# A change to a kernel

A Trainium2 kernel in raw Bass. Each change is traced through the code before it is run; then its result is given, and at the end why.

## The inputs

The reference program's inputs, by name, type and shape:

~~~text
L0_attn_x: float32 [16, 512, 256]
L0_attn_w_qkv: float32 [256, 3072]
L0_attn_w_out: float32 [1024, 256]
L0_attn_q_scale: float32 [64]
L0_attn_k_scale: float32 [64]
L0_ffn_weight_int8: int8 [256, 256]
L0_ffn_weight_scale: float32 [256, 1]
L0_ffn_bias: float32 [256]
L1_attn_wq: float32 [256, 16, 64]
L1_attn_bq: float32 [16, 64]
L1_attn_wk: float32 [256, 16, 64]
L1_attn_bk: float32 [16, 64]
L1_attn_wv: float32 [256, 16, 64]
L1_attn_bv: float32 [16, 64]
L1_attn_wo: float32 [16, 64, 256]
L1_attn_bo: float32 [256]
L1_ffn_fast_b: float32 [16, 16]
L1_ffn_w_fc: float32 [1024, 256]
L1_ffn_w_proj: float32 [256, 1024]
L1_ffn_u: float32 [1024, 16]
L1_ffn_v: float32 [16, 256]
L1_ffn_gate: float32 []
~~~

## The kernel

This version passes the check below. Parts that the changes do not touch are left out, as marked.

~~~python
import itertools
import math
from contextlib import ExitStack
import numpy as np
import concourse.bass as bass
from concourse import mybir
from concourse.alu_op_type import AluOpType as ALU
F32 = mybir.dt.float32
F32R = mybir.dt.float32r
BF16 = mybir.dt.bfloat16
INT8, INT32 = (mybir.dt.int8, mybir.dt.int32)
ACT = mybir.ActivationFunctionType
# ... lines 13 to 16 left out
DC = DIM // P
# ... lines 18 to 20 left out
WS = 128
# ... lines 22 to 36 left out
def semaphores(nc, prefix, *names):
    return {name: nc.alloc_semaphore(f"{prefix}_{name}") for name in names}
# ... lines 39 to 57 left out
            last = e.bn_stats(self.bn[:, t, :], rows[:, t, :])
        if tiles[-1] == TT - 1:
            last.then_inc(g['st_dve'], 1)
            e.wait_ge(g['st_dve'], 2 * unit + 1)
            for t in range(TT):
                last = e.bn_aggr(self.mv[:, t, :], self.bn[:, t, :])
            last.then_inc(g['st_dve'], 1)
            e.wait_ge(g['st_dve'], 2 * unit + 2)
            if due(unit):
                e.wait_ge(g['shift_pool'], unit)
            e.tensor_scalar(self.minus[:, :], self.mv[:, :, 0], -1.0, None, ALU.mult)
            e.tensor_scalar(self.ve[:, :], self.mv[:, :, 1], LN_EPS, None, ALU.add).then_inc(g['var_dve'], 1)
    def rstd(self, e, unit):
        g = self.sems
        e.wait_ge(g['var_dve'], unit + 1)
        if due(unit):
            e.wait_ge(g['y_act'], unit)
        e.tensor_tensor(self.rs[:, :], self.ve[:, :], self.half[:, 0:TT], ALU.pow).then_inc(g['rstd_pool'], 1)
        e.wait_ge(g['rstd_pool'], unit + 1)
        e.tensor_tensor(self.shift[:, :], self.minus[:, :], self.rs[:, :], ALU.mult).then_inc(g['shift_pool'], 1)
    def apply(self, e, unit, rows, tiles=range(TT), done=True):
        g = self.sems
        e.wait_ge(g['shift_pool'], unit + 1)
        for t in tiles:
            last = e.activation(rows[:, t, :], rows[:, t, :], ACT.Identity, bias=self.shift[:, t:t + 1],
                scale=self.rs[:, t:t + 1])
        if done:
            last.then_inc(g['y_act'], 1)
def broadcast_rows(ap, n):
    return ap.rearrange('(a n) -> a n', a=1).to_broadcast([P, n])
def run_attention(nc, io, mem, psum):
    SC, TP, PJ, QK = (psum['sc'], psum['tp'], psum['pj'], psum['qk'])
    TPS = (TP, SC[0][0])
    g = semaphores(nc, 'att', 'x_in', 'x_keep', 'xt_pe', 'xh_act', 'xl_dve', 'pj_pe', 'sq_act', 'rot_dve',
        'rot_pool', 'raw_dve', 'ss_dve', 'rl_act', 'rn_act', 'kn_pool', 'qt_pe', 'qt_dve', 'kt_pe', 'kt_act',
        'sc_pe', 'sm_dve', 'e_act', 'rc_dve', 'exn_pool', 't_pe', 'pt_act', 'pt_dve', 'pv_pe', 'ot_act', 'op_pe',
        'op_dve', 'y_out', 'w1_act', 'w1_pool', 'scale_in', 'trig_in', 'ident_in', 'wo_in', 'trig_dve', 'zero_pool',
        'mask_pool', 'wh_act', 'wl_pool', 'wl_dve')
    norm = Norm(nc, 'ln1', mem)
    whi, wlo, xhi, xlo = (mem['whi'], mem['wlo'], mem['xhi'], mem['xlo'])
    ident, wo, qT, kT, v, ot = (mem['ident'], mem['wo'], mem['qT'], mem['kT'], mem['v'], mem['ot'])
    sm, ex, pt, nm, rs, rc = (mem['sm'], mem['ex'], mem['pt'], mem['nm'], mem['rs'], mem['rc'])
    ra, rb, qr, sq, ss, rl, rn = (mem[k] for k in ('ra', 'rb', 'qr', 'sq', 'ss', 'rl', 'rn'))
    def span(w):
        lo, hi = (max(0, w - 1), min(NW - 1, w + 1))
        return lo, hi, (hi - lo + 1) * WS
    def rows(h):
        return slice(h * DH, (h + 1) * DH)
    def pt_keys(h, k):
        lo, hi, width = span(k)
        off = (lo - k + 1) * WS
        return pt[h][:, k, off:off + width]
    def pt_window(h, w):
        lo, hi, width = span(w)
        first = lo * 3 * WS + (w - lo + 1) * WS
        return pt[h].rearrange('p k n -> p (k n)')[:, first:first + (hi - lo + 1) * 2 * WS].rearrange(
            'p (k n) -> p k n', n=2 * WS)[:, :, 0:WS]
    def blocks(bank, w):
        lo, hi, width = span(w)
        return bank[:, 0:width].rearrange('p (k n) -> p k n', n=WS)
    class Half:
        def __init__(self, b, p, u, first, last):
            self.b, self.p, self.u, self.first, self.last = (b, p, u, first, last)
            self.pair = PAIRS * b + p
            self.window, self.w = (NW * self.pair + 2 * u, 2 * u)
            self.next_window, self.next_w = (self.window + 2, 2 - 2 * u)
            self.next_par = (p + u) % 2
        def has_next(self):
            return not (self.last and (self.p, self.u) == (PAIRS - 1, 1))
        def has_pair(self, k):
            return not (self.last and self.p + k >= PAIRS or self.first and self.p + k < 0)
        def at(self, p, u):
            return (self.p, self.u) == (p, u)
    def run_halves(e, body):
        for b in range(B):
            for p in range(PAIRS):
                for u in range(2):
                    body(e, Half(b, p, u, b == 0, b == B - 1))
    PIECES = [[0], [1], [2, 3], [4, 5], [6, 7]]
    w_in = [nc.alloc_semaphore(f'att_w_in{k}') for k in range(len(PIECES))]
    w_raw = [mem['stage'][:, :], flat(mem['ot'])[:, 0:3 * HD]]
    def piece_columns(k):
        return slice(PIECES[k][0] * 3 * PW, (PIECES[k][-1] + 1) * 3 * PW)
    x_first = [nc.alloc_semaphore(f'att_x_first{k}') for k in range(2)]
    def dma_piece(e, k, c):
        e.dma_start(w_raw[c][:, piece_columns(k)], io['wqkv0'][:, c, piece_columns(k)]).then_inc(w_in[k], 16)
    def act_weights_high(e, k):
        e.wait_ge(w_in[k], 16 * DC)
        for c in range(DC):
            e.activation(whi[:, c, piece_columns(k)], w_raw[c][:, piece_columns(k)],
                ACT.Copy).then_inc(g['wh_act'], 1)
    def weights_low(e, k, c, event):
        e.wait_ge(g['wh_act'], DC * k + c + 1)
        e.tensor_tensor(wlo[:, c, piece_columns(k)], w_raw[c][:, piece_columns(k)],
            whi[:, c, piece_columns(k)].bitcast(F32), ALU.subtract).then_inc(g[event], 1)
    def pool_weights_low(e, k):
        weights_low(e, k, 0, 'wl_pool')
    def dve_weights_low(e, k):
        weights_low(e, k, 1, 'wl_dve')
    def pool_mask(e):
        e.memset(mem['mask'][:, :], 0.0).then_inc(g['zero_pool'], 1)
        e.memset(mem['half'][:, :], -0.5).then_inc(g['zero_pool'], 1)
        e.wait_ge(g['zero_pool'], 2)
        prev, nxt = (mem['mask'][:, 0:WS], mem['mask'][:, 2 * WS:3 * WS])
        e.affine_select(out=prev, in_=prev, compare_op=ALU.is_ge, fill=MASKED, base=0, pattern=[[1, WS]],
            channel_multiplier=-1).then_inc(g['mask_pool'], 1)
        e.affine_select(out=nxt, in_=nxt, compare_op=ALU.is_ge, fill=MASKED, base=0, pattern=[[-1, WS]],
            channel_multiplier=1).then_inc(g['mask_pool'], 1)
    def dve_tables(e):
        e.wait_ge(g['scale_in'], 32)
        e.wait_ge(g['trig_in'], 16)
        scales = mem['scales'][:, :, :].rearrange('p k d -> p (k d)').unsqueeze(1).to_broadcast([P, TT, 2 * DH])
        for j in range(2):
            last = e.tensor_tensor(pair_tables(mem['rot'], j), pair_tables(mem['trig'], j), scales, ALU.mult)
        last.then_inc(g['trig_dve'], 1)
        e.wait_ge(g['trig_dve'], 1)
    def pair_tables(t, j):
        return t[:, :, 2 * j:2 * j + 2, :].rearrange('p t k d -> p t (k d)')
    def rotary(t, j):
        return mem['rot'][:, t, 2 * j:2 * j + 2, :].unsqueeze(2).to_broadcast([P, 2, 2, DH])
    w1_in = [nc.alloc_semaphore(f'att_w1_in{k}') for k in range(2)]
    W1_FIRST, W1_COUNT = (8, 2 * DC * 2)
    w1_hi, w1_lo = (mem[k][:, :, :, :].rearrange('p w c n -> p (w c n)') for k in ('w1_hi', 'w1_lo'))
    w1_raw = [flat(mem['xin'])[:, k * 512:(k + 1) * 512] for k in range(2)]
    def w1_columns(k):
        return slice(k * 512, (k + 1) * 512)
    def w1_piece(at):
        k = 2 * at.p + at.u - W1_FIRST
        return k if at.last and 0 <= k < W1_COUNT else None
    def x_bank(seq, k):
        return TP if (seq, k) == (0, 1) else QK
    def pe_x(e, seq, k):
        if seq:
            e.wait_ge(g['x_in'], 16 * seq)
        else:
            e.wait_ge(x_first[k], 16)
        if (seq, k) == (0, 0):
            e.wait_ge(g['ident_in'], 16)
        for c in range(DC):
            for t in range(2):
                col = (2 * c + t) * P
                last = e.transpose(x_bank(seq, k)[:, col:col + P], mem['xin'][:, 2 * k + t, c * P:(c + 1) * P],
                    ident[:, :])
        last.then_inc(g['xt_pe'], 1)
    def pe_project(e, seq, m, p, t, c):
        if p == 0 and t % 2 == 0 and c == 0:
            e.wait_ge(g['xl_dve'], 2 * seq + 1 + t // 2)
        if c == 0 and due(TT * m + t - 1):
            e.wait_ge(g['rot_dve'], TT * m + t - 1)
        if (seq, t, c) == (0, 0, 0):
            piece = [p in pairs for pairs in PIECES].index(True)
            e.wait_ge(g['wl_pool'], piece + 1)
            e.wait_ge(g['wl_dve'], piece + 1)
        for k, (a, w) in enumerate(((xhi, whi), (xhi, wlo), (xlo, whi))):
            last = e.matmul(PJ[t % 2][:, 0:3 * PW], a[:, c, t * P:(t + 1) * P],
                w[:, c, p * 3 * PW:(p + 1) * 3 * PW], start=c == 0 and k == 0, stop=c == DC - 1 and k == 2,
                skip_group_check=True)
        if c == DC - 1:
            last.then_inc(g['pj_pe'], 1)
    def pe_q_transpose(e, n, m, par):
        e.wait_ge(g['rot_pool'], TT * m + TT)
        if due(n):
            e.wait_ge(g['ot_act'], n)
        for t in range(TT):
            last = e.transpose(QK[:, t * P:(t + 1) * P], qr[par][:, t, 0:PW], ident[:, :])
        last.then_inc(g['qt_pe'], 1)
# ... lines 224 to 270 left out
    def pe_half(e, at):
        n, p, u, i, w = (at.pair, at.p, at.u, at.window, at.w)
        seq, pair = (at.b + (p + 2) // PAIRS, (p + 2) % PAIRS)
        if u == 0 and at.has_pair(-1):
            if p == 1 and not at.first:
                e.wait_ge(g['op_dve'], 2 * at.b)
            if p == 6 and not at.last:
                e.wait_ge(g['xl_dve'], 2 * (at.b + 1) + 1)
            pe_values(e, n - 1, (p - 1) % PAIRS)
        if at.has_next():
            pe_scores(e, at.next_window, n + u, at.next_par, at.next_w)
        if at.at(0, 1) and not at.first:
            pe_out_project(e, at.b - 1, 0)
        if not at.last:
            if at.at(5, 1):
                pe_x(e, at.b + 1, 0)
            if at.at(6, 1):
                pe_x(e, at.b + 1, 1)
        if u == 0:
            if at.has_pair(1):
                pe_q_transpose(e, n, n + 1, (p + 1) % 2)
            pe_transpose_weights(e, i, w, 0, at.has_next())
            if at.has_pair(2):
                pe_project(e, seq, n + 2, pair, w, 0)
                pe_project(e, seq, n + 2, pair, w, 1)
            pe_transpose_weights(e, i, w, 1, at.has_next())
            if at.has_pair(1):
                pe_k_transpose(e, n + 1, (p + 1) % 2)
            pe_transpose_weights(e, i + 1, w + 1, 0, at.has_next())
            pe_transpose_weights(e, i + 1, w + 1, 1, at.has_next())
            if at.has_pair(2):
                pe_project(e, seq, n + 2, pair, w + 1, 0)
                pe_project(e, seq, n + 2, pair, w + 1, 1)
        elif at.at(6, 1):
            pe_transpose_weights(e, i, w, 0, at.has_next())
            pe_transpose_weights(e, i, w, 1, at.has_next())
            pe_transpose_weights(e, i + 1, w + 1, 0, at.has_next())
            if at.has_pair(2):
                pe_project(e, seq, n + 2, pair, w, 0)
                pe_project(e, seq, n + 2, pair, w, 1)
            pe_transpose_weights(e, i + 1, w + 1, 1, at.has_next())
            if at.has_pair(2):
                pe_project(e, seq, n + 2, pair, w + 1, 0)
                pe_project(e, seq, n + 2, pair, w + 1, 1)
        else:
            pe_transpose_weights(e, i, w, 0, at.has_next())
            if at.has_pair(2):
                pe_project(e, seq, n + 2, pair, w, 0)
                pe_project(e, seq, n + 2, pair, w, 1)
            pe_transpose_weights(e, i, w, 1, at.has_next())
            if at.at(0, 1) and not at.first:
                pe_out_project(e, at.b - 1, 1)
            pe_transpose_weights(e, i + 1, w + 1, 0, at.has_next())
            if at.has_pair(2):
                pe_project(e, seq, n + 2, pair, w + 1, 0)
            pe_transpose_weights(e, i + 1, w + 1, 1, at.has_next())
            if at.has_pair(2):
                pe_project(e, seq, n + 2, pair, w + 1, 1)
    def token_half(t, k):
        return t[:, :, 2 * k * P:(2 * k + 2) * P]
    def act_x(e, seq, k):
        e.wait_ge(g['xt_pe'], 2 * seq + k + 1)
        e.activation(token_half(xhi, k), x_bank(seq, k)[:, :].rearrange('p (c n) -> p c n', c=DC),
            ACT.Copy).then_inc(g['xh_act'], 1)
    def act_project(e, m, p, t):
        e.wait_ge(g['pj_pe'], TT * m + t + 1)
        e.activation(v[p % 4][:, t, :], PJ[t % 2][:, 2 * PW:3 * PW], ACT.Copy)
        e.activation(sq[:, t, :], PJ[t % 2][:, 0:2 * PW], ACT.Square).then_inc(g['sq_act'], 1)
    def act_norms(e, m, par):
        e.wait_ge(g['ss_dve'], m + 1)
        e.activation(rl[:, :], ss[:, 1, :], ACT.Ln).then_inc(g['rl_act'], 1)
        e.wait_ge(g['rl_act'], m + 1)
        e.activation(rn[:, par, :], rl[:, :], ACT.Exp, scale=-0.5).then_inc(g['rn_act'], 1)
    def act_k_evacuate(e, m, par):
        e.wait_ge(g['kt_pe'], m + 1)
        e.activation(kT[par][:, :], QK[:, :], ACT.Copy).then_inc(g['kt_act'], 1)
    def act_exp(e, i, w, h):
        lo, hi, width = span(w)
        e.wait_ge(g['sm_dve'], 2 * i + h + 1)
        e.activation(ex[h][w][:, 0:width], sm[h][w % 2][:, 0:width], ACT.Exp, bias=nm[:, w, h:h + 1], scale=-1.0,
            accum_out=rs[:, w, h:h + 1]).then_inc(g['e_act'], 1)
    def act_evacuate_weights(e, i, w):
        lo, hi, width = span(w)
        e.wait_ge(g['t_pe'], 2 * i + 1)
        e.activation(pt_window(0, w), blocks(TP, w), ACT.Copy).then_inc(g['pt_act'], 1)
    def act_o_evacuate(e, n, p):
        e.wait_ge(g['pv_pe'], n + 1)
        if n == 0:
            e.wait_ge(g['wl_dve'], len(PIECES))
        e.activation(ot[:, p, :], QK[:, :], ACT.Copy).then_inc(g['ot_act'], 1)
    def act_next_weights(e, k):
        e.wait_ge(w1_in[k % 2], 16 * (k // 2 + 1))
        e.activation(w1_hi[:, w1_columns(k)], w1_raw[k % 2], ACT.Copy).then_inc(g['w1_act'], 1)
    def act_half(e, at):
        n, p, u, i, w = (at.pair, at.p, at.u, at.window, at.w)
        ahead, next_i, next_w = (at.has_next(), at.next_window, at.next_w)
        if u == 0:
            if at.has_pair(1):
                act_project(e, n + 1, (p + 1) % PAIRS, 3)
            if at.at(2, 0) and not at.first:
                norm.apply(e, at.b - 1, mem['res'])
            if at.has_pair(-1):
                act_o_evacuate(e, n - 1, (p - 1) % PAIRS)
            if at.has_pair(1):
                act_norms(e, n + 1, (p + 1) % 2)
            if ahead:
                act_exp(e, next_i, next_w, 0)
            act_evacuate_weights(e, i, w)
            if ahead:
                act_exp(e, next_i, next_w, 1)
                act_exp(e, next_i + 1, next_w + 1, 0)
            if at.has_pair(2):
                act_project(e, n + 2, (p + 2) % PAIRS, w)
            if at.has_pair(1):
                act_k_evacuate(e, n + 1, (p + 1) % 2)
            act_evacuate_weights(e, i + 1, w + 1)
            if ahead:
                act_exp(e, next_i + 1, next_w + 1, 1)
        else:
            if at.has_pair(2):
                act_project(e, n + 2, (p + 2) % PAIRS, 1)
            if not at.last:
                if at.at(5, 1):
                    act_x(e, at.b + 1, 0)
                if at.at(6, 1):
                    act_x(e, at.b + 1, 1)
            act_evacuate_weights(e, i, w)
            if ahead:
                act_exp(e, next_i, next_w, 0)
                act_exp(e, next_i, next_w, 1)
                act_exp(e, next_i + 1, next_w + 1, 0)
            act_evacuate_weights(e, i + 1, w + 1)
            if ahead:
# ... lines 404 to 409 stand in the diff
        e.wait_ge(g['xh_act'], 2 * seq + k + 1)
        e.tensor_tensor(token_half(xlo, k), x_bank(seq, k)[:, :].rearrange('p (c n) -> p c n', c=DC),
            token_half(xhi, k).bitcast(F32), ALU.subtract).then_inc(g['xl_dve'], 1)
    def dve_rotate(e, m, t):
        e.wait_ge(g['sq_act'], TT * m + t + 1)
        if due(TT * m + t - 1):
            e.wait_ge(g['rot_pool'], TT * m + t - 1)
        heads = 'p (k h d) -> p k h d'
        qk = PJ[t % 2][:, 0:2 * PW].rearrange(heads, k=2, h=2)
        e.tensor_tensor(ra[:, t % 2, :].rearrange(heads, k=2, h=2), qk, rotary(t, 0), ALU.mult)
        last = e.tensor_tensor(rb[:, t % 2, :].rearrange(heads, k=2, h=2), qk, rotary(t, 1), ALU.mult)
        last.then_inc(g['rot_dve'], 1)
    def dve_norms(e, m):
        e.wait_ge(g['sq_act'], TT * m + TT)
        e.tensor_reduce(ss[:, 0, :], sq[:, :, :].rearrange('p t (h d) -> p (t h) d', d=DH), AX.X,
            ALU.add).then_inc(g['raw_dve'], 1)
        e.wait_ge(g['raw_dve'], m + 1)
        e.tensor_scalar(ss[:, 1, :], ss[:, 0, :], NORM_FLOOR ** 2, None, ALU.max).then_inc(g['ss_dve'], 1)
    def dve_q_evacuate(e, m, par):
        e.wait_ge(g['qt_pe'], m + 1)
        e.tensor_copy(qT[par][:, :], QK[:, :]).then_inc(g['qt_dve'], 1)
    def dve_mask_max(e, i, par, w, h):
        lo, hi, width = span(w)
        off = (lo - w + 1) * WS
        e.wait_ge(g['sc_pe'], 2 * i + h + 1)
        if due(2 * i + h - 3):
            e.wait_ge(g['e_act'], 2 * i + h - 3)
        e.tensor_tensor_reduce(out=sm[h][w % 2][:, 0:width], in0=SC[w % 2][h][:, 0:width],
            in1=mem['mask'][:, off:off + width], scale=rn[:, par,
                4 * w + h:4 * w + h + 1], scalar=3e+38, op0=ALU.add,
            op1=ALU.min, accum_out=nm[:, w, h:h + 1]).then_inc(g['sm_dve'], 1)
    def dve_reciprocals(e, i, w):
        e.wait_ge(g['e_act'], 2 * i + 2)
        e.reciprocal(rc[:, w, :], rs[:, w, :]).then_inc(g['rc_dve'], 1)
    def dve_evacuate_weights(e, i, w):
        lo, hi, width = span(w)
        e.wait_ge(g['t_pe'], 2 * i + 2)
        e.tensor_copy(pt_window(1, w), blocks(TPS[1], w)).then_inc(g['pt_dve'], 1)
    def dve_residual(e, seq, k):
        e.wait_ge(g['op_pe'], 2 * seq + k + 1)
        if k == 0:
            e.wait_ge(g['x_keep'], 16 * (seq + 1))
            if due(seq):
                e.wait_ge(g['y_out'], 16 * seq)
        e.tensor_tensor(halves(mem['res'], k), QK[:, :], halves(mem['xres'], k), ALU.add).then_inc(g['op_dve'], 1)
    def dve_stats(e, seq, k):
        e.wait_ge(g['op_dve'], 2 * seq + k + 1)
        norm.stats(e, seq, mem['res'], (2 * k, 2 * k + 1))
    def dve_amax(e, seq, t):
        if t == 0:
            e.wait_ge(norm.sems['y_act'], seq + 1)
        col = TT * seq + t
        e.tensor_reduce(mem['amax'][:, col:col + 1], mem['res'][:, t, :], AX.X, ALU.max, apply_absolute_value=True)
    def dve_half(e, at):
        n, p, u, i, w = (at.pair, at.p, at.u, at.window, at.w)
        ahead, next_i, next_w, par = (at.has_next(), at.next_window, at.next_w, at.next_par)
        out = at.at(0, 1) and not at.first
        if u == 0 and at.has_pair(1):
            dve_rotate(e, n + 1, 3)
            dve_norms(e, n + 1)
        if u == 1 and at.has_pair(2):
            dve_rotate(e, n + 2, 1)
        if not at.first:
            if at.at(1, 0):
                dve_stats(e, at.b - 1, 1)
        if ahead:
            dve_mask_max(e, next_i, par, next_w, 0)
            dve_mask_max(e, next_i, par, next_w, 1)
        if not at.last:
            if at.at(5, 1):
                dve_x(e, at.b + 1, 0)
            if at.at(6, 1):
                dve_x(e, at.b + 1, 1)
        if u == 0 and at.has_pair(1):
            dve_q_evacuate(e, n + 1, (p + 1) % 2)
        if ahead:
            dve_mask_max(e, next_i + 1, par, next_w + 1, 0)
        if out:
            dve_residual(e, at.b - 1, 0)
        dve_evacuate_weights(e, i, w)
        if ahead:
            dve_mask_max(e, next_i + 1, par, next_w + 1, 1)
            dve_reciprocals(e, next_i, next_w)
        if out:
            dve_stats(e, at.b - 1, 0)
            dve_residual(e, at.b - 1, 1)
        dve_evacuate_weights(e, i + 1, w + 1)
        if ahead:
# ... lines 498 to 503 stand in the diff
                    dve_amax(e, at.b - 1, t)
    def pool_rotate(e, m, par, t):
        e.wait_ge(g['rot_dve'], TT * m + t + 1)
        half = 'p (h s d) -> p h s d'
        e.tensor_tensor(qr[par][:, t, :].rearrange(half, h=4, s=2), ra[:, t % 2, :].rearrange(half, h=4, s=2),
            rb[:, t % 2, :].rearrange(half, h=4, s=2)[:, :, ::-1, :], ALU.add).then_inc(g['rot_pool'], 1)
    def pool_k_norm(e, m, par):
        e.wait_ge(g['rn_act'], m + 1)
        e.wait_ge(g['rot_pool'], TT * m + TT)
        keys = qr[par][:, :, PW:2 * PW].rearrange('p t (h d) -> p t h d', d=DH)
        factor = rn[:, par, :].rearrange('p (t h) -> p t h', t=TT)[:, :, 2:4]
        e.tensor_tensor(keys, keys, factor.unsqueeze(3).to_broadcast([P, TT, 2, DH]),
            ALU.mult).then_inc(g['kn_pool'], 1)
    def pool_softmax(e, i, w):
        lo, hi, width = span(w)
        e.wait_ge(g['rc_dve'], i + 1)
        for h in range(2):
            row = ex[h][w][:, 0:width]
            e.tensor_scalar(row, row, 0.0, rc[:, w, h:h + 1], ALU.add, ALU.mult).then_inc(g['exn_pool'], 1)
    def pool_next_weights(e, k):
        e.wait_ge(g['w1_act'], k + 1)
        e.tensor_tensor(w1_lo[:, w1_columns(k)], w1_raw[k % 2], w1_hi[:, w1_columns(k)].bitcast(F32),
            ALU.subtract).then_inc(g['w1_pool'], 1)
    def pool_half(e, at):
        n, p, u, i, w = (at.pair, at.p, at.u, at.window, at.w)
        if u == 0 and at.has_pair(1):
            pool_rotate(e, n + 1, (p + 1) % 2, 3)
            pool_k_norm(e, n + 1, (p + 1) % 2)
        if u == 1 and at.has_pair(2):
            pool_rotate(e, n + 2, p % 2, 1)
        if at.has_next():
            pool_softmax(e, at.next_window, at.next_w)
            pool_softmax(e, at.next_window + 1, at.next_w + 1)
        if at.has_pair(2):
            pool_rotate(e, n + 2, p % 2, w)
        if at.at(1, 0) and not at.first:
            norm.rstd(e, at.b - 1)
        if at.first and (at.at(0, 1) or at.at(2, 1)):
            pool_weights_low(e, 3 + p // 2)
        if w1_piece(at) is not None:
            pool_next_weights(e, w1_piece(at))
    x_tiles = io['x'].rearrange('(b t p) d -> b p t d', t=TT, p=P)
    y_tiles = io['y1'].rearrange('(b t p) d -> b p t d', t=TT, p=P)
    with nc.Block() as block:
        @block.sync
        def _(e):
            def load(seq):
                e.wait_ge(g['xt_pe'], 2 * seq)
                e.dma_start(mem['xin'][:, :, :], x_tiles[seq]).then_inc(g['x_in'], 16)
            def keep(seq):
                e.wait_ge(g['op_dve'], 2 * seq)
                e.dma_start(mem['xres'][:, :, :], x_tiles[seq]).then_inc(g['x_keep'], 16)
            def store(seq):
                e.wait_ge(norm.sems['y_act'], seq + 1)
                e.dma_start(y_tiles[seq + 1], mem['res'][:, :, :]).then_inc(g['y_out'], 16)
            for k in range(2):
                e.dma_start(mem['xin'][:, 2 * k:2 * k + 2, :], x_tiles[0][:, 2 * k:2 * k + 2]).then_inc(x_first[k],
                    16)
            for k in range(len(PIECES)):
                dma_piece(e, k, 0)
# ... lines 564 to 569 stand in the diff
            for b in range(B - 2):
                load(b + 2)
                keep(b + 1)
                store(b)
            keep(B - 1)
            store(B - 2)
            e.wait_ge(g['xt_pe'], 2 * B)
            raw = io['wqkv1'][:, DC:3 * DC, :].rearrange('p k n -> p (k n)')
            for k in range(W1_COUNT):
                if k >= 2:
                    e.wait_ge(g['w1_pool'], k - 1)
                e.dma_start(w1_raw[k % 2], raw[:, w1_columns(k)]).then_inc(w1_in[k % 2], 16)
            store(B - 1)
            e.wait_ge(g['y_out'], 16 * B)
            e.wait_ge(g['x_in'], 16 * (B - 1))
            for signal in w1_in:
                e.wait_ge(signal, 16 * (W1_COUNT // 2))
        @block.gpsimd
        def _(e):
            pool_mask(e)
# ... lines 590 to 601 stand in the diff
            norm.rstd(e, B - 1)
# ... lines 603 to 611 stand in the diff
            for k in range(2):
                act_x(e, 0, k)
            act_weights_high(e, 0)
            for t in range(TT):
# ... lines 616 to 631 stand in the diff
        @block.vector
        def _(e):
            for k in range(2):
                dve_x(e, 0, k)
            dve_weights_low(e, 0)
            dve_tables(e)
            for t in range(TT):
                dve_rotate(e, 0, t)
                if t == 1:
                    dve_weights_low(e, 1)
            dve_norms(e, 0)
# ... lines 643 to 658 stand in the diff
                dve_stats(e, B - 1, k)
            for t in range(TT):
                dve_amax(e, B - 1, t)
        @block.tensor
        def _(e):
            for k in range(2):
                pe_x(e, 0, k)
            for m, t in [(0, 0), (0, 1), (0, 2), (0, 3), (1, 0), (1, 1)]:
                for c in range(DC):
                    pe_project(e, 0, m, m, t, c)
            pe_q_transpose(e, 0, 0, 0)
            for c in range(DC):
                pe_project(e, 0, 1, 1, 2, c)
            pe_k_transpose(e, 0, 0)
            for c in range(DC):
                pe_project(e, 0, 1, 1, 3, c)
            pe_scores(e, 0, 0, 0, 0)
            run_halves(e, pe_half)
            pe_values(e, B * PAIRS - 1, PAIRS - 1)
            e.wait_ge(g['ot_act'], B * PAIRS)
            for k in range(2):
                pe_out_project(e, B - 1, k)
def attention_memory(nc, stack, shared):
    def sb(name, shape, dt=F32):
        return stack.enter_context(nc.sbuf_tensor('a_' + name, shape, dt))
    mem = {k: sb(k, v) for k, v in dict(scales=[P, 2, DH], rot=[P, TT, 4, DH], stage=[P, 3 * HD], wo=[P, HC, DIM],
        ot=[P, PAIRS, S], mask=[P, 3 * WS], half=[P, TT * 4], xin=[P, TT, DIM], xres=[P, TT, DIM], res=[P, TT,
            DIM], ra=[P, 2, 2 * PW], rb=[P, 2, 2 * PW],
        sq=[P, TT, 2 * PW], ss=[P, 2, TT * 4], rl=[P, TT * 4], rn=[P, 2, TT * 4], nm=[P, NW, 2], rs=[P, NW, 2],
        rc=[P, NW, 2], **Norm.buffers('ln1')).items()}
    mem['whi'], mem['wlo'] = (sb(k, [P, DC, 3 * HD], F32R) for k in ('whi', 'wlo'))
    mem['xhi'], mem['xlo'] = (sb(k, [P, DC, S], F32R) for k in ('xhi', 'xlo'))
    for k in ('qT', 'kT'):
        mem[k] = [sb(f'{k}{i}', [P, S]) for i in range(2)]
    mem['qr'] = [sb(f'qr{i}', [P, TT, 2 * PW]) for i in range(2)]
    mem['v'] = [sb(f'v{i}', [P, TT, PW]) for i in range(4)]
    mem['weights'] = sb('pt', [P, 2 * NW * 3 * WS])
    pt = mem['weights'][:, :].rearrange('p (h k n) -> p h k n', h=2, k=NW)
    mem['pt'] = [pt[:, h, :, :] for h in range(2)]
    for k, n in dict(sm=2, ex=4).items():
        mem[k] = [[sb(f'{k}{h}{i}', [P, 3 * WS]) for i in range(n)] for h in range(2)]
    mem.update(shared)
    mem['trig'] = flat(mem['res']).rearrange('p (t k d) -> p t k d', t=TT, k=4)
    return mem
def attention_psum(nc, stack):
    def ps(name):
        return stack.enter_context(nc.psum_tensor(name, [P, 512], F32))
    return {'sc': [[ps(f'sc{j}{h}') for h in range(2)] for j in range(2)], 'tp': ps('tp'),
        'pj': [ps('pj0'), ps('pj1')],
        'qk': ps('qk')}
def run_layers(nc, io, mem, psum):
    K_BANK, V_BANK, Q_BANK = psum['a']
    O, D, T = (psum['o'], psum['d'], psum['t'])
    g = semaphores(nc, 'lay', 'y_in', 'qf_dve', 'xr_act', 'xi_pe', 'xi_act', 'f0_pe', 'f0_dve', 'yb_pool',
        's2_pool', 'y2_pe', 'y2h_act', 'y2l_dve', 'k_pe', 'v_pe', 'q_pe', 'h_pe', 'kr_act', 'ke_act', 'ku_dve',
        'v_dve', 'kv_dve', 'qr_act', 'qe_act', 'qt_dve', 'qu_dve', 'ql_act', 'qz_act', 'at_dve', 'al_pool', 'o_pe', 'o_dve',
        'gs_act', 'gb_pool', 'gc_dve', 'gl_act', 'gz_act', 'gm_dve', 'y3_pool', 'y3_pe', 'y3h_act', 'y3l_dve',
        'r_act', 'sq_dve', 'rh_act', 'rl_pool', 'd_pe', 'p_dve', 'y4_pool', 'last_dve', 'y_out')
    i = semaphores(nc, 'in', 'int8', 'rows', 'fc', 'bias', 'rank', 'proj', 'wo', 'wq')
    w = semaphores(nc, 'wts', 'set_pool', 'top_dve', 'top_pe', 'xs_dve', 'chain', 'ready_dve', 'tern_dve', 'tr_pe',
        'tr_act', 'bu_pe',
        'bu_dve', 'lr_pe', 'lr_dve', 'fhi_act', 'diag_dve', 'psc_pe', 'wq_act', 'wq_pool', 'wo_act', 'wo_pool', 'sum_dve')
    n2, n3, n4 = (Norm(nc, name, mem) for name in ('ln2', 'ln3', 'ln4'))
    ident, xs = (mem['ident'], mem['xs'])
    T16 = T[:, :].bitcast(BF16)
    FIRST, LAST = (-3, B + 2)
    def inside(s):
        return 0 <= s < B
    def kv_unit(b, c):
        return (b + 1, c - 1) if c else (b, HC - 1)
    def at_unit(b, c):
        return (b, c - 1) if c else (b - 1, HC - 1)
    def out_unit(b, c):
        return (b, c - 2) if c >= 2 else (b - 1, HC - 2 + c)
    def square_unit(b, c):
        return (b - 2, c - 1) if c else (b - 3, FC - 1)
    def down_unit(b, c):
        if b < B or (b, c) == (B, 0):
            return square_unit(b, c)
        if (b, c) == (B, 1):
# ... lines 739 to 1216 left out
        kv, at, square = (kv_unit(b, c), at_unit(b, c), square_unit(b, c))
# ... lines 1218 to 1315 left out
        e.tensor_scalar(mem['at'], mem['z'], factor, term, ALU.mult, ALU.add).then_inc(g['at_dve'], 1)
# ... lines 1317 to 1379 left out
        kv, at = (kv_unit(b, c), at_unit(b, c))
# ... lines 1381 to 1489 left out
        square, at = (square_unit(b, c), at_unit(b, c))
# ... lines 1491 to 1586 left out
def layers_memory(nc, stack, shared):
# ... lines 1588 to 1619 left out
    first, second, third = (y3[0:2], [flat(mem['g1']), flat(mem['g2'])], [two_slots(5), y3[2]])
    for k, pair in dict(rows=first, less=second, tern=third).items():
        mem['fc_' + k] = [t.rearrange('p (c n) -> p c n', n=DIM) for t in pair]
    mem['proj_rows'], mem['proj_less'], mem['proj_tern'] = (first, third, second)
# ... lines 1624 to 1687 left out
~~~

## The check

Each version is built for the chip and then run in the instruction-level simulator with its race detector on. The run must end, and the outputs must be finite and agree with the reference within bounds. A version can fail by a data race, a semaphore race, a deadlock, NaN or inf, wrong values, a read of memory that it has not written, or a refusal by the build. The simulator fills memory that was never written with NaN and refuses most reads of bytes that still belong to an earlier tile.

## Change 1, to the kernel above

~~~diff
--- before.py
+++ after.py
@@ -404,6 +404,8 @@
                 act_exp(e, next_i + 1, next_w + 1, 1)
             if at.has_pair(2):
                 act_project(e, n + 2, (p + 2) % PAIRS, w)
+        if at.first and (at.at(0, 0) or at.at(2, 0)):
+            act_weights_high(e, 3 + p // 2)
         if w1_piece(at) is not None:
             act_next_weights(e, w1_piece(at))
     def dve_x(e, seq, k):
@@ -498,6 +500,8 @@
             dve_reciprocals(e, next_i + 1, next_w + 1)
         if at.has_pair(2):
             dve_rotate(e, n + 2, w)
+        if at.first and (at.at(0, 1) or at.at(2, 1)):
+            dve_weights_low(e, 3 + p // 2)
         if not at.first:
             for t, step in enumerate(((2, 1), (3, 0), (3, 1), (4, 0))):
                 if at.at(*step):
@@ -564,6 +568,8 @@
                 if k == 0:
                     e.dma_start(mem['trig'], io['trig'].rearrange('(t p) k d -> p t k d',
                         p=P)).then_inc(g['trig_in'], 16)
+            for signal in w_in:
+                e.wait_ge(signal, 16 * DC)
             e.dma_start(mem['wo'][:, :, :], io['wo0'].rearrange('(c p) n -> p c n', p=P)).then_inc(g['wo_in'], 16)
             e.dma_start(mem['xres'][:, :, :], x_tiles[0]).then_inc(g['x_keep'], 16)
             load(1)
@@ -590,12 +596,12 @@
             pool_weights_low(e, 0)
             for t in range(TT):
                 pool_rotate(e, 0, 0, t)
-                if t == 1:
+                if t == 0:
                     pool_weights_low(e, 1)
+            pool_weights_low(e, 2)
             pool_k_norm(e, 0, 0)
             for t in range(TT - 1):
                 pool_rotate(e, 1, 1, t)
-            pool_weights_low(e, 2)
             for w in range(2):
                 pool_softmax(e, w, w)
             run_halves(e, pool_half)
@@ -603,9 +609,9 @@
         @block.scalar
         def _(e):
             e.dma_start(mem['ident'][:, :], io['ident']).then_inc(g['ident_in'], 16)
+            dma_piece(e, 0, 1)
             for c, name in enumerate(('q_scale', 'k_scale')):
                 e.dma_start(mem['scales'][:, c, :], broadcast_rows(io[name], DH)).then_inc(g['scale_in'], 16)
-            dma_piece(e, 0, 1)
             e.preload_act_table_set('natural_log_exp_and_others')
             for k in range(1, len(PIECES)):
                 dma_piece(e, k, 1)
@@ -616,16 +622,14 @@
                 act_project(e, 0, 0, t)
                 if t == 1:
                     act_weights_high(e, 1)
+            act_weights_high(e, 2)
             act_norms(e, 0, 0)
             for t in range(TT - 1):
                 act_project(e, 1, 1, t)
             act_k_evacuate(e, 0, 0)
-            act_weights_high(e, 2)
             for w in range(2):
                 for h in range(2):
                     act_exp(e, w, w, h)
-            for k in range(3, len(PIECES)):
-                act_weights_high(e, k)
             run_halves(e, act_half)
             act_o_evacuate(e, B * PAIRS - 1, PAIRS - 1)
             norm.apply(e, B - 1, mem['res'])
@@ -643,16 +647,14 @@
             for t in range(2):
                 dve_rotate(e, 1, t)
             dve_q_evacuate(e, 0, 0)
+            dve_weights_low(e, 2)
             dve_rotate(e, 1, 2)
-            dve_weights_low(e, 2)
             e.wait_ge(g['mask_pool'], 2)
             for w in range(2):
                 for h in range(2):
                     dve_mask_max(e, w, 0, w, h)
             for w in range(2):
                 dve_reciprocals(e, w, w)
-            for k in range(3, len(PIECES)):
-                dve_weights_low(e, k)
             run_halves(e, dve_half)
             for k in range(2):
                 dve_residual(e, B - 1, k)
~~~

### Trace

1. The diff, hunk by hunk:
 - `act_half`: at halves (0,0) and (2,0) of the first sequence, `act_weights_high(e, 3 + p // 2)`, so pieces 3 and 4. It reads `w_raw`, writes `whi` and raises `wh_act`.
 - `dve_half`: at (0,1) and (2,1), `dve_weights_low` of pieces 3 and 4. It writes `wlo` and raises `wl_dve`.
 - sync: waits on every `w_in` at 16*DC before the `wo` load.
 - gpsimd: `pool_weights_low(e, 1)` after t == 0 instead of t == 1. Piece 2 goes before `pool_k_norm`.
 - scalar: piece 0's DMA goes before the scale loads. `act_weights_high(e, 2)` goes before `act_norms`. The loop over pieces 3 and 4 is removed.
 - vector: piece 2 goes before `dve_rotate(e, 1, 2)`. The loop over pieces 3 and 4 is removed.

2. Sync waits. DC is 2, because only c = 0 and c = 1 have raw buffers and each piece has one DMA per c. Each `w_in[k]` therefore reaches 32 = 16*DC. Both queues issue their pieces without waiting on compute, so the waits are met. The full count is required, which agrees with the Trainium skill on DMA semaphores (DMA: Bandwidth & Descriptors). This place closes.

3. Does pool piece 1 after t == 0 stall the start? It needs `wh_act` >= 3, raised by ACT after `act_project(e, 0, 0, 1)`, which needs `pj_pe` 2. PE issues tile 1 with `due(0)`; an index of 0 or below demands at most a zero count. DVE's rotation of t = 2 wants `rot_pool` 1, which Pool raised at t = 0 before the moved call. DVE's t = 3 wants `rot_pool` 2, and Pool gets there once piece 1 is done. No cycle.

4. Piece 2. ACT raises `wh_act` 5 and 6 after project t = 3, which needs `pj_pe` 4. PE's t = 3 needs `rot_dve` 2. Pool waits for 5 after its fourth rotation, and DVE waits for 6 after `dve_q_evacuate`. ACT's `act_weights_high(e, 2)` depends only on `w_in[2]` and queue order. Closed.

5. Order of counts. `wh_act` goes 2, 4, 6 in the prologue, 8 at ACT half (0,0), and 10 at ACT half (2,0). `weights_low` waits for `DC * k + c + 1`: DVE needs 8 for piece 3 and 10 for piece 4; Pool needs 7 and 9. `wl_dve` goes 3 in the prologue, 4 at DVE half (0,1), and 5 at DVE half (2,1).

6. Do the projections get their pieces? The first projection of pair p is issued at PE half (p-2, 0). Pair 2 needs counts of 3, which are ready. Pair 4 at half (2,0) needs `wl_pool` and `wl_dve` 4, raised at (0,1). Pair 6 at (4,0) needs 5, raised at (2,1) if that half is reached.

7. Who else waits on these events? `w_raw[1]` is `flat(mem['ot'])[:, 0:3 * HD]`, so raw weights sit in `ot` until DVE has consumed them. `act_o_evacuate` guards that:
 `if n == 0: e.wait_ge(g['wl_dve'], len(PIECES))`, which means 5. The diff does not change it.

8. When does ACT meet it? In `act_half`, u == 0, `if at.has_pair(-1): act_o_evacuate(e, n - 1, ...)`. At p = 0 of the first sequence, `self.first and self.p + k < 0` holds, so it is skipped. At p = 1, u = 0, n is 1 and the call is for n = 0. ACT waits there for `wl_dve` >= 5.

9. Can `wl_dve` reach 5 by then? The fifth increment is `dve_weights_low(e, 4)` at DVE half (2,1). It waits for `wh_act` >= 10. The tenth increment is in ACT's half (2,0), later in the same ACT program than the blocked half (1,0). `wh_act` stands at 8 and `wl_dve` at 4. Before the change, the removed loops supplied the last two of the five pieces before `run_halves`, so the wait was met.

10. Could another instruction raise `wl_dve`? Only `dve_weights_low` passes `'wl_dve'` in the printed code, at pieces 0, 1, 2 and the new calls. ACT executes its stream in order (the Trainium skill, PSUM — Partial Sum Buffer, calls ScalarE's queue strict FIFO), so nothing behind the wait can run.

11. Operands of the moved calls are the same tensors on the same engines, so no new legality question arises. The reuse of `ot` stays protected by the very wait that blocks.

12. Weighing: the prologue and halves (0,0) and (0,1) have no cycle in the printed lines. At half (1,0) ACT waits for DVE's piece 4, which waits for ACT's half (2,0). This holds on every schedule, with no earlier race found. The forecast is a deadlock.

Verdict before the run: it deadlocks (chance of passing: 2 in 100).

### Result

The version deadlocked.

~~~text
DeadlockException: Deadlock detected!
simulate(): machine quiescent with 26 timeline(s) still parked — deadlock:
  core 0 I-17682: parked on SemWait { wait: SyncWait { sync_type: semaphore, id: 127, ant_name: Some("att_ot_act"), wait_mode: sem_ge_imm, wait_value: Some(1), wait_reg: None }, receive_overhead_ns: 29 }
  core 0 I-246: parked on SemWait { wait: SyncWait { sync_type: semaphore, id: 112, ant_name: Some("att_rn_act"), wait_mode: sem_ge_imm, wait_value: Some(3), wait_reg: None }, receive_overhead_ns: 8 }
  core 0 I-3347: parked on SemWait { wait: SyncWait { sync_type: semaphore, id: 142, ant_name: Some("att_wl_dve"), wait_mode: sem_ge_imm, wait_value: Some(5), wait_reg: None }, receive_overhead_ns: 8 }
[cut]
~~~

## Trying a fix

Steps 7 to 9 hold: I-3347's `att_wl_dve` wait for 5 is ACT's at half (1,0). The repair must match waits to bytes: `ot` pairs 0 to 2 overlap raw pieces 0 to 2, pairs 3 to 5 overlap pieces 3 and 4.

~~~diff
--- before.py
+++ after.py
@@ -357,4 +357,6 @@
         e.wait_ge(g['pv_pe'], n + 1)
         if n == 0:
+            e.wait_ge(g['wl_dve'], len(PIECES) - 2)
+        if n == 3:
             e.wait_ge(g['wl_dve'], len(PIECES))
         e.activation(ot[:, p, :], QK[:, :], ACT.Copy).then_inc(g['ot_act'], 1)
~~~

Count 3 comes from DVE's prologue. Count 5 comes at DVE half (2,1), after ACT's (2,0), and is wanted only at ACT's (4,0), so the cycle opens. Pair 3 starts at column 1536, exactly where piece 3 starts, so no unread raw weight is overwritten. The remaining risk is an ordering in left-out lines that the removed loops supplied, or a later fault that the deadlock hid. Chance of passing: 90 in 100.

The patched version passed the check.

The pass confirms that the two waits open the cycle and keep the overwrite of `ot` guarded; the patched version was not run on a chip. It cures the fault and keeps every hunk of the change. At n = 3 it asks for one count more than that overwrite needs, since pair 3 overlaps piece 3 alone; the overwrite at n = 4 is the first that needs 5, because pair 4 overlaps piece 4. These columns take `PW` as 128 and `S` as 512. Their definitions are left out, but the `QK` transposes and the full copies of that 512-column bank into `qT` and `ot` fit these sizes. The forecast has 5 wanted "only at ACT's (4,0)", but PE half (4,0) wants it too, through `e.wait_ge(g['wl_dve'], piece + 1)`.

## Why change 1 failed

A wait may not ask for a count that rests on work behind it in the same in-order program. The rule comes from the code's waits plus the Trainium skill's strict FIFO for ScalarE, so a chip would hang too (not run). Before the change, the scalar and vector loops converted the last two pieces ahead of `run_halves`, and this kept the wait on `len(PIECES)` clear of the halves.

The trace in hindsight. The forecast of a deadlock was right and by the true cause. Steps 7 to 9 decided it, and they hold. Recounted, piece 3 needs 7 on Pool and 8 on DVE, and piece 4 needs 9 and 10, as written. What steps 3, 4 and 6 say of the earlier conversions and of the projections' needs of 3, 4 and 5 is borne out for the check by the patched version, which keeps those lines. The deciding steps did not rest on left-out lines; step 3 did use `due`, whose definition is not printed.

To carry over. When work is moved later in an engine's program, check every wait for a count that the moved work supplies, and follow that count back to see whether it depends on instructions behind the waiting one on the same in-order engine. Where the wait guards a reused buffer, work out by columns which count each overwrite really needs.
